# A change to a kernel

A Trainium2 kernel in raw Bass. Each change is traced through the code before it is run; then its result is given, and at the end why.

## The inputs

From the reference program:

~~~python
kernel_name = 'mk_conv_preact_d2_conv_nhwc128_1a0757'
~~~

The reference program's inputs, by name, type and shape:

~~~text
x: float32 [16, 128, 128, 128]
L0_conv_w_qkv: float32 [128, 384]
L0_conv_w_out: float32 [128, 128]
L0_conv_b_out: float32 [128]
L0_conv_g_ln: float32 [1, 1, 1, 128]
L0_conv_b_ln: float32 [1, 1, 1, 128]
L1_conv_A_kernel: float32 [128, 7, 7]
L1_conv_B_kernel: float32 [128, 7, 7]
L1_conv_gate_A_kernel: float32 [128, 7, 7]
L1_conv_gate_B_kernel: float32 [128, 7, 7]
L1_conv_W_out: float32 [128, 128]
L1_conv_b_out: float32 [128]
~~~

## The kernel

This version passes the check below. Parts that the changes do not touch are left out, as marked.

~~~python
from contextlib import ExitStack
import numpy as np
import concourse.bass as bass
from concourse import mybir
F32 = mybir.dt.float32
BF16 = mybir.dt.bfloat16
ALU = mybir.AluOpType
ACT = mybir.ActivationFunctionType
AX = mybir.AxisListType
P = 128
IMGS, HT, WD, C = 16, 128, 128, 128
N = HT * WD
HEADS, DH = 4, 32
GROUP = 4
GN_EPS, LN_EPS, H_EPS = 1e-5, 1e-5, 1e-6
KS = 7
TAPS = KS * KS
STEPS = 8
EXP_MAX = 30.0
A_FREE = 1.0 - 0.5 ** STEPS
TPC = 8
CT = TPC * P
NCH = N // CT
ROWS_CH = CT // WD
BR, BC_ = 16, 8
NP_, NQ = HT // BR, WD // BC_
PADL = 3
QUADS = [(0, 0, 0, 0), (0, 1, 0, 2), (1, 0, 10, 0), (1, 1, 10, 2)]
CB = 4
NBLK = C // CB
GCH = 16
NGRP = C // GCH
BPG = GCH // CB
WCOL = 4 * (BC_ + BC_ - 2)
NCOL = 4 * BC_
NROW = 6
NARROW_J = NROW * BC_
NARROW_K = 64 + NARROW_J
# ... lines 39 to 48 left out
def build(nc, x, w_qkv, w_out0, b_out0, g_ln, b_ln, kB, kGB, kA, kGA, w_out1, b_out1,
          ident_d, group_d, head_d, sel_d, out):
    x1_d = nc.dram_tensor("x1_rows", (IMGS, HT, WD, C), F32).ap()
    x1s_d = nc.dram_tensor("x1_by_block_row", (IMGS, BR, WD, NP_, C), F32).ap()
    x1e_d = nc.dram_tensor("x1_first_column", (IMGS, BR, BC_, NP_, C), F32).ap()
    wide_d = nc.dram_tensor("toeplitz_wide", (NBLK, P, BR * CB * WCOL), BF16).ap()
    narrow_d = nc.dram_tensor("toeplitz_narrow", (NBLK, NARROW_K, NROW * CB * NCOL), BF16).ap()
    corner_d = nc.dram_tensor("corner_factors", (IMGS, C, TAPS), F32).ap()
    norm_d = nc.dram_tensor("norm_rows", (IMGS, 2, C), F32).ap()
    with ExitStack() as whole:
# ... lines 59 to 76 stand in the diff
    def then(self, ins):
        ins.then_inc(self.sem, 1)
        self.n += 1
        self.eng.wait_ge(self.sem, self.n)
def setup(nc, kB, kGB, ident_d, group_d, sel_d, b_ln, wide_d, narrow_d, ident, group, bln_col):
    NB = BR * 2 + 6 * 2
    BANKS = 4
    STORED = 16 * BPG * (len(BANDS) + 2)
    with ExitStack() as ctx:
        sb = lambda n, s, d=F32: ctx.enter_context(nc.sbuf_tensor(n, s, d))
        ps = lambda n, s, d=F32: ctx.enter_context(nc.psum_tensor(n, s, d))
        sem = lambda n: ctx.enter_context(nc.semaphore(n))
# ... lines 89 to 94 left out
        psT = [ps(f"psT{k}", [P, 512]) for k in range(BANKS)]
        s_const = sem("a_const")
# ... lines 97 to 101 left out
        block = ctx.enter_context(nc.Block())
# ... lines 103 to 105 left out
        def evac(eng_copy, j, k, half):
            q, dp, dq, r, c0 = rows[j]
            ns = BC_ - c0
            src = psT[k][:, 0:ns * 4 * GCH].rearrange("p (s m c) -> p c m s", m=4, c=GCH)
            if q < 2:
                dst = wtab[half][:, r, :, q * 32:q * 32 + 4 * ns].rearrange("p c (m s) -> p c m s", m=4)
            else:
                dst = ntab[half][:, q - 2, r - (BR - NROW)].rearrange("p c (m s) -> p c m s", m=4)[:, :, :, c0:]
            return eng_copy(dst, src)
        @block.sync
        def _(sp):
            sp.wait_ge(s_dve, 1)
            for dst, src in ((ident[:], ident_d), (group[:], group_d), (self32[:], sel_d),
                             (taps[0:TAPS, 0, :], kB), (taps[0:TAPS, 1, :], kGB), (bln_col[:], b_ln)):
                sp.dma_start(dst, src).then_inc(s_const, 16)
            with sp.Fori(0, NGRP // 2) as it:
                for half in range(2):
                    for k in range(BANKS):
                        sp.wait_ge(s_tfree[k], it * (2 * NB // BANKS) + (half + 1) * (NB // BANKS))
                    for b in range(BPG):
                        blk = it * (2 * BPG) + half * BPG + b
                        cs = slice(b * CB, (b + 1) * CB)
                        for g, (lo, hi) in enumerate(BANDS):
                            ps_ = slice(g * 32, (g + 1) * 32)
                            sp.dma_start(wide_d[blk, ps_, lo * CB * WCOL:hi * CB * WCOL].rearrange(
                                "p (r e) -> p r e", r=hi - lo),
                                wtab[half][ps_, lo:hi, cs, :].rearrange("p r c e -> p r (c e)")
                            ).then_inc(s_tstored[half], 16)
                        for z, (lo, n) in enumerate(((0, 64), (64, NARROW_J))):
                            sp.dma_start(narrow_d[blk, lo:lo + n].rearrange("p (r e) -> p r e", r=NROW),
                                         ntab[half][0:n, z, :, cs, :].rearrange("p r c e -> p r (c e)")
                                         ).then_inc(s_tstored[half], 16)
            for half in range(2):
                sp.wait_ge(s_tstored[half], STORED * NGRP // 2)
        @block.tensor
        def _(pe):
            pe.wait_ge(s_ready, 1)
            with pe.Fori(0, NGRP) as g:
                for j, (q, dp, dq, r, c0) in enumerate(rows):
                    k = j % BANKS
                    pe.wait_ge(s_tfree[k], g * (NB // BANKS) + j // BANKS)
                    i0 = 21 - (r + 6 - BR * dp)
                    for s in range(c0, BC_):
                        j0 = 13 - (s + 6 - BC_ * dq)
                        mm = nc.tensor.matmul(
                            psT[k][:, (s - c0) * 4 * GCH:(s - c0 + 1) * 4 * GCH],
                            sel[:, j0, i0:i0 + BR, :].rearrange("t i j -> t (i j)"), tap_hl[:, :, bass.ds(g * GCH, GCH)],
                            start=True, stop=True)
                    mm.then_inc(s_trow, 1)
        @block.scalar
        def _(act):
            with act.Fori(0, NGRP // 2) as it:
                for half in range(2):
                    for j in range(1, NB, 2):
                        act.wait_ge(s_trow, it * (2 * NB) + half * NB + j + 1)
                        if j == 1:
                            act.wait_ge(s_tstored[half], it * STORED)
                        evac(nc.scalar.copy, j, j % BANKS, half).then_inc(s_tfree[j % BANKS], 1)
        @block.vector
        def _(dve):
            t = Tally(dve, s_dve)
            t.then(nc.vector.memset(taps[:], 0.0))
            dve.wait_ge(s_const, 16 * NCONST)
            for j0 in range(14):
                t.then(nc.vector.tensor_copy(sel[:, j0], self32[:].rearrange("t (a b) -> t a b", b=ZJ)[:, :, j0:j0 + BC_]))
            t.then(nc.vector.tensor_scalar(taps[:, 0, :], taps[:, 0, :], 0.5, None, ALU.mult))
            t.then(nc.vector.tensor_copy(tap_hl[:, 0:2, :], taps[:]))
            for half in range(2):
                t.then(nc.vector.memset(ntab[half][:].rearrange("p q r c e -> p (q r c e)"), 0.0))
            nc.vector.tensor_tensor(tap_hl[:, 2:4, :], taps[:], tap_hl[:, 0:2, :],
                                    ALU.subtract).then_inc(s_ready, 1)
            with dve.Fori(0, NGRP // 2) as it:
                for half in range(2):
                    for j in range(0, NB, 2):
                        dve.wait_ge(s_trow, it * (2 * NB) + half * NB + j + 1)
                        if j == 0:
                            dve.wait_ge(s_tstored[half], it * STORED)
                        evac(nc.vector.tensor_copy, j, j % BANKS, half).then_inc(s_tfree[j % BANKS], 1)
def norm_scale(nc, dve, t, psG, stat, var, s_stat):
    t.then(nc.vector.tensor_copy(stat[:].rearrange("p a b -> p (a b)"), psG[:, 0:2 * IMGS]))
    t.then(nc.vector.tensor_tensor(var[:], stat[:, 0, :], stat[:, 0, :], ALU.mult))
    ins = nc.vector.tensor_tensor(var[:], stat[:, 1, :], var[:], ALU.subtract)
    ins.then_inc(s_stat, 1)
    dve.wait_ge(s_stat, 1)
    nc.vector.tensor_scalar(var[:], var[:], 0.0, GN_EPS, ALU.max, ALU.add).then_inc(s_stat, 1)
    dve.wait_ge(s_stat, 2)
def layer0(nc, x, w_qkv, w_out0, b_out0, g_ln, head_d, x1_d, x1s_d, x1e_d, ident, group, sums2):
# ... lines 193 to 196 left out
    with ExitStack() as ctx:
        sb = lambda n, s, d=F32: ctx.enter_context(nc.sbuf_tensor(n, s, d))
        ps = lambda n, s, d=F32: ctx.enter_context(nc.psum_tensor(n, s, d))
        sem = lambda n: ctx.enter_context(nc.semaphore(n))
# ... lines 201 to 249 left out
        psO = ps("psProj", [P, CT])
        psC = ps("psCtx", [P, 512])
        psG = ps("psGram", [P, 512])
        s_const = sem("b_const")
# ... lines 254 to 264 left out
        s_st = sem("b_stat_steps")
# ... lines 266 to 302 left out
        block = ctx.enter_context(nc.Block())
# ... lines 304 to 543 left out
        def _(dve):
# ... lines 545 to 604 left out
            def add_up(n, gb):
# ... lines 606 to 611 left out
                nc.vector.scalar_tensor_tensor(acc[:], acc[:], corr[:, m:m + 1], psC[:, 0:C],
                                               ALU.mult, ALU.add).then_inc(acc_done, 1)
            def mean_context(img, gb):
# ... lines 615 to 617 left out
                nc.vector.tensor_scalar(accn[:], acc[:], rk[:], None, ALU.mult).then_inc(s_m, 1)
# ... lines 619 to 626 left out
            def sum_q(n, gb):
# ... lines 628 to 630 left out
                nc.vector.tensor_reduce(qsum[:, m, :], qv, AX.X, ALU.add).then_inc(s_qsum, 1)
                dve.wait_ge(s_qsum, gb)
                nc.vector.reciprocal(qinv[:, m, :], qsum[:, m, :]).then_inc(s_qinv, 1)
            def centre_q(n, gb):
# ... lines 635 to 641 left out
                nc.vector.tensor_tensor(qv, v, mx, ALU.subtract).then_inc(q_subbed, 1)
            def take_gram(img, gc):
                dve.wait_ge(g_done, gc - 2)
                nc.vector.tensor_copy(gsum[:, 0:1], psG[:, C:W1])
                nc.vector.tensor_tensor(gram[:], psG[:, 0:C], ident[:], ALU.mult).then_inc(s_gram, 1)
                dve.wait_ge(s_gram, img * 2 - 1)
                nc.vector.tensor_reduce(gsum[:, 1:2], gram[:], AX.X, ALU.add).then_inc(s_gram, 1)
                dve.wait_ge(s_gram, img * 2)
                at = slice(img - 1, img) if isinstance(img, int) else bass.ds(img - 1, 1)
                nc.vector.tensor_copy(sums2[:, :, at].squeeze(2), gsum[:]).then_inc(g_taken, 1)
            def image(img, steps):
                for n in range(steps):
# ... lines 654 to 660 left out
                    if n == 1 and image_live(img):
                        dve.wait_ge(s_m, img * 7 + 5)
                        nc.vector.tensor_tensor(ctxT[:], psC[:, 256:384], head[:], ALU.mult).then_inc(s_m, 1)
                    if live(img, gc - 2):
                        scale_rows(n, gc)
                    if n == 1 and image_live(img):
                        dve.wait_ge(s_m, img * 7 + 7)
                        dve.wait_ge(o_ready, img * NCH)
                        nc.vector.tensor_tensor(M[:], psC[:, 384:512], brow[:], ALU.add).then_inc(s_mready, 1)
# ... lines 670 to 688 left out
        def _(pool):
            nc.gpsimd.memset(half[:], -0.5).then_inc(s_fill, 1)
            nc.gpsimd.memset(ceps[:], C * LN_EPS).then_inc(s_fill, 1)
            pool.wait_ge(s_fill, 2)
            def image(img, steps):
                for n in range(steps):
                    ga, gb, gc = indices(img, n)
                    if live(img, gc - 2):
                        pool.wait_ge(s_vsum, gc - 1)
                        nc.gpsimd.tensor_tensor(rstd[:, n % 2, :], vsum[:, n % 2, :], ceps[:], ALU.add
                                                ).then_inc(s_rstd1, 1)
                        pool.wait_ge(s_rstd1, gc - 1)
                        nc.gpsimd.tensor_tensor(rstd[:, n % 2, :], rstd[:, n % 2, :], half[:], ALU.pow
                                                ).then_inc(s_rstd, 1)
                    if n == 0 and image_live(img + 1):
                        pool.wait_ge(s_st, (img + 1) * 5 + 4)
                        nc.gpsimd.tensor_tensor(norm[:, 0:1], var[:], half[:, 0:1], ALU.pow).then_inc(s_pow, 1)
                    if live(img, gc - 2):
                        m, owner = (n - 2) % NCH, img if n >= 2 else img - 1
                        pool.wait_ge(s_y, gc - 1)
                        nc.gpsimd.tensor_tensor(y[:], y[:], grow[:].unsqueeze(1).to_broadcast([P, TPC, C]), ALU.mult
                                                ).then_inc(s_yg, 1)
                        pool.wait_ge(s_yg, gc - 1)
                        pool.wait_ge(s_xc[m % 4], owner * (4 * NCH) + m // 4 * 16 + 16)
                        v = xc[m % 4][:, :, 0:C]
                        nc.gpsimd.tensor_tensor(v, v, y[:], ALU.add).then_inc(s_x1, 1)
                    if live(img, gb - 1):
                        pool.wait_ge(s_qinv, gb)
                        k = (n - 1) % 2
                        qv = q[k][:].rearrange("p t (h d) -> p (t h) d", d=DH)
# ... lines 719 to 743 stand in the diff
        bb = sb("bb", [P, 2])
        half = sb("minus_half2", [P, IMGS])
# ... lines 746 to 753 stand in the diff
        s_pow = sem("c_pow")
# ... lines 755 to 786 stand in the diff
            pool.wait_ge(s_pow, 1)
            pool.wait_ge(s_stat, 2)
            nc.gpsimd.tensor_tensor(scale2[:], var[:], half[:], ALU.pow).then_inc(s_pow, 1)
        @block.tensor
        def _(pe):
            pe.wait_ge(s_sums, 1)
            nc.tensor.matmul(psG[:, 0:2 * IMGS], group[:], stat[:].rearrange("p a b -> p (a b)"),
                             start=True, stop=True).then_inc(s_sums, 1)
# ... lines 795 to 829 stand in the diff
            bln = lambda: bln_col[:]
            t.then(nc.vector.tensor_scalar(cross[:], sums2[:, 0, :], bln(), 2.0, ALU.mult, ALU.mult))
            t.then(nc.vector.tensor_tensor(cross[:], sums2[:, 1, :], cross[:], ALU.add))
            t.then(nc.vector.tensor_scalar(bb[:, 0:1], bln(), float(N), None, ALU.mult))
            t.then(nc.vector.tensor_tensor(bb[:, 1:2], bb[:, 0:1], bln(), ALU.mult))
            t.then(nc.vector.tensor_scalar(stat[:, 0, :], sums2[:, 0, :], bb[:, 0:1], None, ALU.add))
            nc.vector.tensor_scalar(stat[:, 1, :], cross[:], bb[:, 1:2], None, ALU.add).then_inc(s_sums, 1)
            dve.wait_ge(s_sums, 2)
            norm_scale(nc, dve, t, psG, stat, var, s_stat)
            dve.wait_ge(s_pow, 2)
            t.then(nc.vector.tensor_scalar(stat[:, 0, :], stat[:, 0, :], bln(), -1.0, ALU.subtract, ALU.mult))
# ... lines 841 to 876 stand in the diff
    WR, NR, DR, CR = 3, 2, 2, 3
    STG, RES = 3, 4
# ... lines 879 to 884 stand in the diff
        sem = lambda n: ctx.enter_context(nc.semaphore(n))
        xhl = [sb(f"xhl{k}", [P, NBLK, 2, MB, CB], BF16) for k in range(2)]
        down = sb("down", [P, DR, 2, P, CB], BF16)
        wide = sb("wide", [P, WR, BR, CB, WCOL], BF16)
        narrow = sb("narrow", [P, NR, NROW, CB, NCOL], BF16)
        stage = [sb(f"stage{k}", [P, NP_, C]) for k in range(STG)]
        ubuf = sb("ubuf", [P, GCH, OP])
        hT = sb("hT", [C, 2, HS * P])
        res = sb("res", [P, RES, BC_ * C])
# ... lines 894 to 898 left out
        psC = [ps(f"psC{k}", [P, CB, 2, P]) for k in range(CR)]
        psH = ps("psH", [C, HS, P])
        psO = ps("psO", [P, HS * C])
        s_const = sem("d_const")
        s_chain = sem("d_chain")
        s_bias = sem("d_bias")
        s_bias_k = sem("d_bias_k")
# ... lines 906 to 911 stand in the diff
        s_wrap = sem("d_wrap")
        s_down = sem("d_down")
# ... lines 914 to 918 left out
        xh_done = sem("d_xh")
# ... lines 920 to 931 left out
        s_added = sem("d_added")
        block = ctx.enter_context(nc.Block())
# ... lines 934 to 939 stand in the diff
        downs = down[:].rearrange("p k a m e -> p (k a m e)").bitcast(F32).rearrange(
            "p (k a q b w) -> p k a q (b w)", k=DR, a=2, q=NQ, w=CW)
        def words(b):
            return xhl[b][:].rearrange("p k a m e -> p (k a m e)").bitcast(F32).rearrange(
                "p (k a q f) -> p k a q f", a=2, k=NBLK, q=NQ + 1)
        def planes(b):
            return xhl[b][:].rearrange("p k a m e -> p (k a m e)").bitcast(F32).rearrange(
                "p (c f) -> p c f", c=C)[:, :, 0:OP]
        def column(st):
            return st // 2 if st % 2 else NQ // 2 + st // 2
# ... lines 950 to 957 stand in the diff
        def wide_before(blk):
            return blk - WR if blk >= WR else (-2, -1, -3)[blk]
        def stage_before(st):
            return st - STG if st >= STG else (-1, -3, -2)[st]
        def uses(n, ring, k):
            return (n - k + ring - 1) // ring
        def known(count):
            return not isinstance(count, int) or count > 0
# ... lines 966 to 968 left out
        def fixes(t):
# ... lines 970 to 978 stand in the diff
                    sp.wait_ge(conv_ready, count)
                for g in (0, 2, 1, 3):
                    lo, hi = BANDS[g]
                    rows = slice(g * 32, (g + 1) * 32)
                    sp.dma_start(wide[rows, blk % WR, lo:hi].rearrange("p r c e -> p (r c e)"),
                                 wide_d[blk, rows, lo * CB * WCOL:hi * CB * WCOL]).then_inc(s_w[blk % WR], 16)
            def load_narrow(img, blk):
                count = img * NBLK + blk - NR + 1
                if known(count):
                    sp.wait_ge(conv_ready, count)
                sp.dma_start(narrow[0:NARROW_K, blk % NR].rearrange("p r c e -> p (r c e)"), narrow_d[blk]
                             ).then_inc(s_n[blk % NR], 16)
            def load_nrow(n):
                count = n * NST
                if known(count):
                    sp.wait_ge(s_normed, count)
# ... lines 995 to 1008 stand in the diff
                    sp.wait_ge(s_fixed, count)
                sp.dma_start(cor[:], corner_d[oi]).then_inc(s_cor, 16)
            def load_res(oi, r):
                k = r % RES
                count = 16 * (oi * (BR // RES) + r // RES)
                if known(count):
                    sp.wait_ge(s_out[k], count)
                src = x1_d[oi, r:HT:BR].rearrange("p (q s) c -> q p (s c)", s=BC_)
                sp.dma_start(res[:, k, :], src).then_inc(s_res[k], 16)
            def store(oi, r):
                sp.wait_ge(s_added, oi * HR + 2 * r + 2)
                dst = out[oi, r:HT:BR].rearrange("p (q s) c -> q p (s c)", s=BC_)
                sp.dma_start(dst, res[:, r % RES, :]).then_inc(s_out[r % RES], 16)
            def image(img, par, has_conv, has_out, has_stage):
# ... lines 1023 to 1026 left out
                for s in range(SLOTS):
                    blk = s // 2
                    if has_conv and s % 2:
# ... lines 1030 to 1033 left out
                        if blk + NR < NBLK:
                            load_narrow(img, blk + NR)
                        elif has_stage:
                            load_narrow(img + 1, blk + NR - NBLK)
                    if has_out and s >= 12 and s % 3 == 0 and s // 3 - 4 < BR:
                        store(img - 1, s // 3 - 4)
                    if has_out and s >= 4 and s % 3 == 1 and s // 3 - 1 < BR:
# ... lines 1041 to 1058 stand in the diff
            image(IMGS - 1, 1, True, True, False)
            image(IMGS, 0, False, True, False)
            for k in range(RES):
                sp.wait_ge(s_out[k], 16 * IMGS * BR // RES)
        @block.gpsimd
        def _(pool):
            def scale_stage(n, st):
# ... lines 1066 to 1073 stand in the diff
                pool.wait_ge(s_chain, 3)
                pool.wait_ge(s_scaled, scaled)
                count = img * NBLK + blk - DR + 1
                if known(count):
                    pool.wait_ge(conv_ready, count)
                if blk == 0:
                    pool.wait_ge(s_wrap, img + 1)
                    pool.wait_ge(xl_done, img * NST + NST)
                if not isinstance(img, int):
                    pool.sem_inc(s_go, 1)
                src, dst = words(par)[:, blk], downs[:, blk % DR]
# ... lines 1085 to 1089 left out
                nc.gpsimd.tensor_copy(dst[hi, :, :, last:], src[lo, :, 1:NQ + 1, 0:CW]).then_inc(s_down, 1)
# ... lines 1091 to 1104 left out
            for blk in range(DR):
                move_down(0, 0, blk, NST)
            image(0, 0, True, False, True)
            with pool.Fori(0, (IMGS - 2) // 2) as it:
                image(it * 2 + 1, 1, True, True, True)
                image(it * 2 + 2, 0, True, True, True)
# ... lines 1111 to 1116 stand in the diff
            TERMS = ((0, 0), (0, 1), (1, 0))
            def conv_wide(img, par, blk, ci):
                dst = psC[blk % CR][:, ci].rearrange("p v (r s) -> p r v s", s=BC_)
                tab = wide[:, blk % WR, :, ci, :]
# ... lines 1121 to 1129 left out
            def conv_narrow(blk, ci):
                dst = psC[blk % CR][:, ci].rearrange("p v (r s) -> p r v s", s=BC_)[:, BR - NROW:]
# ... lines 1132 to 1136 left out
            def conv_first(img, par, blk):
                if blk == 0:
                    pe.wait_ge(xh_done, img * NST + NST)
                    pe.wait_ge(xl_done, img * NST + NST)
                    pe.wait_ge(s_wrap, img + 1)
                count = img * NBLK + wide_before(blk) + 1
                if known(count):
                    pe.wait_ge(s_prod, count)
                k = blk % WR
                pe.wait_ge(s_w[k], img * (64 * uses(NBLK, WR, k)) + 64 * (blk // WR + 1))
                for ci in range(0, CB, 2):
                    conv_wide(img, par, blk, ci)
            def conv_second(img, par, blk):
                pe.wait_ge(s_n[blk % NR], img * (16 * NBLK // NR) + 16 * (blk // NR + 1))
# ... lines 1151 to 1157 left out
            def turn(oi, par, t):
                if t == 0:
                    pe.wait_ge(h_done, oi * NGRP + NGRP)
                count = oi * HR + t
                if known(count):
                    pe.wait_ge(ht_evac, count)
# ... lines 1164 to 1167 left out
            def project(oi, t):
# ... lines 1169 to 1171 left out
                count = oi * HR + t
                if known(count):
                    pe.wait_ge(s_added, count)
# ... lines 1175 to 1180 left out
            def image(img, par, has_conv, has_out, has_stage):
                for s in range(SLOTS):
# ... lines 1183 to 1186 left out
                    t = row_at(s)
                    if has_out and t >= 2:
                        project(img - 1, t - 2)
# ... lines 1190 to 1195 stand in the diff
            image(IMGS - 1, 1, True, True, False)
            image(IMGS, 0, False, True, False)
        @block.scalar
        def _(act):
            def high_stage(n, par, st, old):
# ... lines 1201 to 1207 stand in the diff
                nc.scalar.activation(dst, psC[blk % CR][:, :, 1, :], ACT.Tanh, scale=0.5).then_inc(th_done, 1)
            def expo(img, g):
                act.wait_ge(s_expo, img * NGRP + g + 1)
                nc.scalar.activation(uflat, uflat, ACT.Exp).then_inc(s_exp, 1)
            def logarithm(img, g):
                act.wait_ge(s_exp, img * NGRP + g + 1)
                nc.scalar.activation(uflat, uflat, ACT.Ln, bias=1.0).then_inc(s_ln, 1)
            def evacuate(oi, t):
                act.wait_ge(ht_ready, oi * HR + t + 1)
                count = oi * HR + max(t - 1, 0)
                if known(count):
                    act.wait_ge(o_ready, count)
                nc.scalar.activation(hT[:, t % 2, :], psH[:].rearrange("p s m -> p (s m)"), ACT.Copy,
                                     bias=A_FREE * H_EPS, scale=A_FREE).then_inc(ht_evac, 1)
            def image(img, par, has_conv, has_out, has_stage):
                for s in range(SLOTS):
                    blk, g = s // 2, s // 2 // BPG
                    if s % 2:
# ... lines 1226 to 1229 left out
                        if blk == 0 and has_out:
                            expo(img - 1, NGRP - 1)
                    elif blk % BPG == 1:
                        if g and has_conv:
                            logarithm(img, g - 1)
                        if g == 0 and has_out:
# ... lines 1236 to 1245 stand in the diff
                image(it * 2 + 2, 0, True, True, True)
            image(IMGS - 1, 1, True, True, False)
            image(IMGS, 0, False, True, False)
        @block.vector
        def _(dve):
# ... lines 1251 to 1256 left out
            dve.wait_ge(s_const, 48)
            t_.then(nc.vector.tensor_tensor(bias, bias, bl, ALU.add))
            for i in range(3):
                ins = nc.vector.tensor_copy(bias3[:, i, :], bias)
                if i == 2:
                    t_.then(ins)
                else:
                    ins.then_inc(s_bias, 1)
                    dve.wait_ge(s_bias, i + 1)
# ... lines 1266 to 1277 stand in the diff
                v = words(par)
                nc.vector.tensor_copy(v[:, :, :, NQ, :], v[:, :, :, 0, :]).then_inc(s_wrap, 1)
            def product(img, par, blk):
                dve.wait_ge(th_done, img * NBLK + blk + 1)
                tb = planes(par)[:, blk * CB:(blk + 1) * CB]
                nc.vector.scalar_tensor_tensor(tb, tb, 1.0, psC[blk % CR][:, :, 0, :], ALU.add, ALU.mult).then_inc(s_prod, 1)
# ... lines 1284 to 1291 left out
            def fix(oi, t):
# ... lines 1293 to 1297 left out
                v = hT[:, t % 2, :].rearrange("p (s m) -> p s m", m=P)
                at = (NQ - 1) * NP_ + pr if side else pr
# ... lines 1300 to 1305 stand in the diff
                dve.wait_ge(s_res[k], 16 * (oi * (BR // RES)) + 16 * (r // RES + 1))
                part = res[:, k, (t % 2) * HS * C:(t % 2 + 1) * HS * C]
                nc.vector.tensor_tensor(part, psO[:], part, ALU.add).then_inc(s_added, 1)
            def image(img, par, has_conv, has_out, has_stage):
                for s in range(SLOTS):
# ... lines 1311 to 1323 left out
                    if has_out and 0 <= row_at(s - 1) < HR and row_at(s - 1) // 2 in FIX:
                        fix(img - 1, row_at(s - 1))
                    if has_stage and s >= 6 and s % 3 == 0 and s // 3 - 2 < NST:
                        shift_stage(img + 1, s // 3 - 2)
                    if has_stage and s >= 10 and s % 3 == 1 and s // 3 - 3 < NST:
# ... lines 1329 to 1334 stand in the diff
            for st in range(NST):
                shift_stage(0, st)
                low_stage(0, 0, st)
# ... lines 1338 to 1369 left out
~~~

## The check

Each version is built for the chip and then run in the instruction-level simulator with its race detector on. The run must end, and the outputs must be finite and agree with the reference within bounds. A version can fail by a data race, a semaphore race, a deadlock, NaN or inf, wrong values, a read of memory that it has not written, or a refusal by the build. The simulator fills memory that was never written with NaN and refuses most reads of bytes that still belong to an earlier tile.

## Change 1, to the kernel above

~~~diff
--- before.py
+++ after.py
@@ -59,18 +59,19 @@
         def keep(name, shape, dt=F32):
             return whole.enter_context(nc.sbuf_tensor(name, shape, dt))
         ident = keep("ident", [P, P])
+        scale2 = keep("scale2", [P, IMGS])
+        shift2 = keep("shift2", [P, IMGS])
         with ExitStack() as early:
             def hold(name, shape):
                 return early.enter_context(nc.sbuf_tensor(name, shape, F32))
             group = hold("group", [P, P])
             bln_col = hold("bln_col", [P, 1])
-            scale2 = hold("scale2", [P, IMGS])
-            shift2 = hold("shift2", [P, IMGS])
             sums2 = hold("sums2", [P, 2, IMGS])
             setup(nc, kB, kGB, ident_d, group_d, sel_d, b_ln, wide_d, narrow_d, ident, group, bln_col)
             layer0(nc, x, w_qkv, w_out0, b_out0, g_ln, head_d, x1_d, x1s_d, x1e_d, ident, group, sums2)
-            corner_block(nc, kA, kGA, x1_d, norm_d, corner_d, ident, group, bln_col, sums2, scale2, shift2)
-        layer1(nc, w_out1, b_out1, b_ln, x1_d, x1s_d, x1e_d, wide_d, narrow_d, norm_d, corner_d, ident, out)
+            norm_block(nc, norm_d, ident, group, bln_col, sums2, scale2, shift2)
+        layer1(nc, w_out1, b_out1, b_ln, kA, kGA, x1_d, x1s_d, x1e_d, wide_d, narrow_d, norm_d, corner_d, ident,
+               scale2, shift2, out)
 class Tally:
     def __init__(self, eng, sem):
         self.eng, self.sem, self.n = eng, sem, 0
@@ -719,25 +720,11 @@
                         iv = qinv[:, k, :].unsqueeze(2).to_broadcast([P, TPC * HEADS, DH])
                         nc.gpsimd.tensor_tensor(qv, qv, iv, ALU.mult).then_inc(s_qn, 1)
             all_images(pool, image)
-def corner_block(nc, kA, kGA, x1_d, norm_d, corner_d, ident, group, bln_col, sums2, scale2, shift2):
-    HW_ = KS - 1
-    WIN = 2 * HW_ + 1
-    LO, HI = HW_ * WIN, (HW_ + 1) * WIN
-    PIECES = [(0, WD - HW_, HW_), (HW_, 0, KS)]
+def norm_block(nc, norm_d, ident, group, bln_col, sums2, scale2, shift2):
     with ExitStack() as ctx:
         sb = lambda n, s, d=F32: ctx.enter_context(nc.sbuf_tensor(n, s, d))
         ps = lambda n, s, d=F32: ctx.enter_context(nc.psum_tensor(n, s, d))
         sem = lambda n: ctx.enter_context(nc.semaphore(n))
-        tok = sb("tok", [P, 2, 2, C])
-        win = sb("win", [C, WIN, WIN, IMGS])
-        gate = sb("gate", [C, KS, KS, IMGS])
-        a = sb("a", [C, KS, KS, IMGS])
-        cpow = sb("cpow", [C, KS, KS, IMGS])
-        cp1 = sb("cp1", [C, KS, KS, IMGS])
-        corner = sb("corner", [C, KS, KS, IMGS])
-        factors = sb("factors", [C, IMGS, TAPS])
-        ka = sb("ka", [C, TAPS])
-        kga = sb("kga", [C, TAPS])
         stat = sb("stat2", [P, 2, IMGS])
         var = sb("var2", [P, IMGS])
         cross = sb("cross", [P, IMGS])
@@ -746,8 +733,6 @@
         rows = sb("norm_rows_sb", [IMGS, 2, C])
         psG = ps("psG2", [P, 512])
         psR = ps("psR", [P, 2, 128])
-        psT = [ps(f"psTok{k}", [P, 2, P]) for k in range(2)]
-        s_const = sem("c_const")
         s_chain = sem("c_chain")
         s_sums = sem("c_sums")
         s_stat = sem("c_stat")
@@ -755,32 +740,12 @@
         s_norm = sem("c_norm_ready")
         s_rows = sem("c_rows")
         s_rout = sem("c_rows_out")
-        s_factors = sem("c_factors")
-        s_tok = [sem(f"c_tok{k}") for k in range(2)]
-        s_turned = sem("c_turned")
-        s_win = [sem(f"c_win{k}") for k in range(2)]
-        s_gate = sem("c_gate")
-        s_sig = sem("c_sigmoids")
         block = ctx.enter_context(nc.Block())
         @block.sync
         def _(sp):
-            sp.dma_start(ka[:], kA).then_inc(s_const, 16)
-            sp.dma_start(kga[:], kGA).then_inc(s_const, 16)
-            for pair in range(IMGS // 2):
-                for k in range(2):
-                    sp.wait_ge(s_win[k], pair * 4)
-                    im = x1_d[pair * 2 + k]
-                    for a, r, nr in ((0, HT - HW_, HW_), (1, 0, KS)):
-                        at = 0
-                        for _, c0, nj in PIECES:
-                            sp.dma_start(tok[at:at + nr * nj, k, a, :], im[r:r + nr, c0:c0 + nj, :]
-                                         ).then_inc(s_tok[k], 16)
-                            at += nr * nj
             sp.wait_ge(s_rows, 2)
             sp.dma_start(norm_d, rows[:]).then_inc(s_rout, 16)
-            sp.wait_ge(s_factors, 1)
-            sp.dma_start(corner_d.rearrange("i c e -> c i e"), factors[:]).then_inc(s_rout, 16)
-            sp.wait_ge(s_rout, 32)
+            sp.wait_ge(s_rout, 16)
         @block.gpsimd
         def _(pool):
             nc.gpsimd.memset(half[:], -0.5).then_inc(s_pow, 1)
@@ -795,35 +760,6 @@
             pe.wait_ge(s_norm, 1)
             nc.tensor.transpose(psR[0:IMGS, 0, :], scale2[:], ident[:])
             nc.tensor.transpose(psR[0:IMGS, 1, :], shift2[:], ident[:]).then_inc(s_rows, 1)
-            for pair in range(IMGS // 2):
-                for k in range(2):
-                    pe.wait_ge(s_tok[k], pair * 64 + 64)
-                    pe.wait_ge(s_win[k], pair * 4)
-                    nc.tensor.transpose(psT[k][:, 0, 0:LO], tok[0:LO, k, 0, :], ident[0:LO, 0:LO])
-                    nc.tensor.transpose(psT[k][:, 1, 0:HI], tok[0:HI, k, 1, :], ident[0:HI, 0:HI]
-                                        ).then_inc(s_turned, 1)
-        @block.scalar
-        def _(act):
-            act.wait_ge(s_norm, 1)
-            for pair in range(IMGS // 2):
-                for k in range(2):
-                    img = pair * 2 + k
-                    act.wait_ge(s_turned, pair * 2 + k + 1)
-                    for half_, rows_, nr in ((0, slice(0, HW_), HW_), (1, slice(HW_, WIN), KS)):
-                        at = 0
-                        for col, _, ncol in PIECES:
-                            cols = slice(col, col + ncol)
-                            src = psT[k][:, half_, at:at + nr * ncol].rearrange("p (r c) -> p r c", c=ncol)
-                            nc.scalar.activation(win[:, rows_, cols, img], src, ACT.Identity,
-                                                 bias=shift2[:, img:img + 1], scale=scale2[:, img:img + 1]
-                                                 ).then_inc(s_win[k], 1)
-                            at += nr * ncol
-            flat = lambda z: z[:].rearrange("p a b i -> p (a b i)")
-            act.wait_ge(s_gate, TAPS)
-            nc.scalar.activation(flat(gate), flat(gate), ACT.Sigmoid).then_inc(s_sig, 1)
-            act.wait_ge(s_gate, TAPS + 1)
-            nc.scalar.activation(flat(cpow), flat(a), ACT.Sigmoid, scale=-1.0).then_inc(s_sig, 1)
-            nc.scalar.activation(flat(corner), flat(a), ACT.Sigmoid).then_inc(s_sig, 1)
         @block.vector
         def _(dve):
             t = Tally(dve, s_chain)
@@ -841,36 +777,8 @@
             nc.vector.tensor_tensor(shift2[:], stat[:, 0, :], scale2[:], ALU.mult).then_inc(s_norm, 1)
             dve.wait_ge(s_rows, 1)
             nc.vector.tensor_copy(rows[:], psR[0:IMGS, :, :]).then_inc(s_rows, 1)
-            dve.wait_ge(s_const, 32)
-            for k in range(2):
-                dve.wait_ge(s_win[k], 4 * (IMGS // 2))
-            for u in range(KS):
-                for v in range(KS):
-                    i = u * KS + v
-                    src = win[:, HW_ - u:HW_ - u + KS, HW_ - v:HW_ - v + KS, :].rearrange("p a b i -> p a (b i)")
-                    dst = gate[:].rearrange("p a b i -> p a (b i)")
-                    if i == 0:
-                        ins = nc.vector.tensor_scalar(dst, src, kga[:, 0:1], None, ALU.mult)
-                    else:
-                        dve.wait_ge(s_gate, i)
-                        ins = nc.vector.scalar_tensor_tensor(dst, src, kga[:, i:i + 1], dst, ALU.mult, ALU.add)
-                    ins.then_inc(s_gate, 1)
-            f3 = lambda z: z[:].rearrange("p a b i -> p (a b) i")
-            dve.wait_ge(s_sig, 1)
-            nc.vector.tensor_tensor(f3(a), f3(gate), ka[:].unsqueeze(2).to_broadcast([C, TAPS, IMGS]),
-                                    ALU.mult).then_inc(s_gate, 1)
-            dve.wait_ge(s_sig, 3)
-            flat = lambda z: z[:].rearrange("p a b i -> p (a b i)")
-            for i in range(3):
-                t.then(nc.vector.tensor_scalar(flat(cp1), flat(cpow), 1.0, 1.0 if i else 1.0 / A_FREE,
-                                               ALU.add, ALU.mult))
-                if i == 2:
-                    nc.vector.tensor_tensor(factors[:].rearrange("p i e -> p e i"), f3(corner), f3(cp1), ALU.mult
-                                            ).then_inc(s_factors, 1)
-                else:
-                    t.then(nc.vector.tensor_tensor(flat(corner), flat(corner), flat(cp1), ALU.mult))
-                    t.then(nc.vector.tensor_tensor(flat(cpow), flat(cpow), flat(cpow), ALU.mult))
-def layer1(nc, w_out1, b_out1, b_ln, x1_d, x1s_d, x1e_d, wide_d, narrow_d, norm_d, corner_d, ident, out):
+def layer1(nc, w_out1, b_out1, b_ln, kA, kGA, x1_d, x1s_d, x1e_d, wide_d, narrow_d, norm_d, corner_d, ident,
+           scale2, shift2, out):
     MB = (NQ + 1) * NP_
     NST = NQ
     SLOTS = 2 * NBLK
@@ -879,6 +787,12 @@
     HR = 2 * BR
     HS = BC_ // 2
     OP = BR * BC_
+    TOK = 4
+    TAP0 = 6
+    HW_ = KS - 1
+    WIN = 2 * HW_ + 1
+    LO, HI = HW_ * WIN, (HW_ + 1) * WIN
+    PIECES = [(0, WD - HW_, HW_), (HW_, 0, KS)]
     with ExitStack() as ctx:
         sb = lambda n, s, d=F32: ctx.enter_context(nc.sbuf_tensor(n, s, d))
         ps = lambda n, s, d=F32: ctx.enter_context(nc.psum_tensor(n, s, d))
@@ -906,6 +820,16 @@
         s_w = [sem(f"d_wide{k}") for k in range(WR)]
         s_n = [sem(f"d_narrow{k}") for k in range(NR)]
         s_st = [sem(f"d_stage{k}") for k in range(STG)]
+        s_first = [sem(f"d_first_stage{st}") for st in range(NST)]
+        s_taps = sem("d_corner_taps")
+        s_tok = [sem(f"d_token{k}") for k in range(TOK)]
+        s_turned = [sem(f"d_token_turned{k}") for k in range(TOK)]
+        s_win = [sem(f"d_window{k}") for k in range(TOK)]
+        s_gate = sem("d_corner_gate")
+        s_sig = sem("d_corner_sigmoids")
+        s_poly = sem("d_corner_powers")
+        s_factors = sem("d_corner_ready")
+        s_cout = sem("d_corner_stored")
         s_turn = sem("d_stage_begun")
         s_nrow = sem("d_nrow")
         s_cor = sem("d_corner")
@@ -934,6 +858,24 @@
         uflat = ubuf[:].rearrange("p z f -> p (z f)")
         bias, bl = uflat[0:1, 0:C], uflat[0:1, C:2 * C]
         bias3 = uflat.bitcast(BF16)[0:1, 4 * C:7 * C].rearrange("p (a c) -> p a c", a=3)
+        early_stage = xhl[1][:].rearrange("p k a m e -> p (k a m e)").bitcast(F32)
+        def stage_of(n, st):
+            if isinstance(n, int) and n == 0:
+                return early_stage[:, st * NP_ * C:(st + 1) * NP_ * C].rearrange("p (b c) -> p b c", c=C)
+            return stage[st % STG][:]
+        resf = res[:].rearrange("p r f -> p (r f)")
+        NW, NF = WIN * WIN * IMGS, TAPS * IMGS
+        win = resf[:, 0:NW].rearrange("p (a b i) -> p a b i", a=WIN, b=WIN)
+        gatef = resf[:, NW:NW + NF]
+        gate_view = gatef.rearrange("p (a f) -> p a f", a=KS)
+        ka = resf[:, NW + NF:NW + NF + TAPS]
+        kga = resf[:, NW + NF + TAPS:NW + NF + 2 * TAPS]
+        cpow, corner, cp1 = (resf[:, z * NF:(z + 1) * NF] for z in range(3))
+        factors = gatef.rearrange("p (i e) -> p i e", e=TAPS)
+        tok = hT[:].rearrange("p a f -> p (a f)").rearrange("p (k a c) -> p k a c", k=TOK, a=2)
+        def psT(k):
+            v = (psH[:].rearrange("p s m -> p (s m)") if k < 2 else psO[:]).rearrange("p (k a m) -> p k a m", k=2, a=2)
+            return v[:, k % 2]
         FIX = {HT - 3 + y - (NP_ - 1) * BR if y < 3 else y - 3: (NP_ - 1 if y < 3 else 0, y) for y in range(KS)}
         NFIX = 2 * len(FIX)
         CW = CB // 2
@@ -950,8 +892,8 @@
         def half_of(b, a, st):
             q = column(st)
             return xhl[b][:, :, a, q * NP_:(q + 1) * NP_, :].rearrange("p k b e -> p b k e")
-        def rows_of(st):
-            return stage[st % STG][:].rearrange("p b (k e) -> p b k e", e=CB)
+        def rows_of(n, st):
+            return stage_of(n, st).rearrange("p b (k e) -> p b k e", e=CB)
         ROW_AT = {6 + 3 * t // 2: t for t in range(HR + 2)}
         def row_at(s):
             return ROW_AT[s] if s in ROW_AT else -1
@@ -970,9 +912,6 @@
             return sum(1 for z in range(t + 1) if z // 2 in FIX)
         @block.sync
         def _(sp):
-            for dst, src in ((w[:], w_out1), (bias, b_out1.partition_broadcast(1)),
-                             (bl, b_ln.rearrange("c o -> o c"))):
-                sp.dma_start(dst, src).then_inc(s_const, 16)
             def load_wide(img, blk):
                 count = img * NBLK + wide_before(blk) + 1
                 if known(count):
@@ -995,14 +934,26 @@
                 sp.dma_start(nrow[:], norm_d[n].partition_broadcast(P)).then_inc(s_nrow, 16)
             def load_stage(n, st):
                 k, q = st % STG, column(st)
+                first = isinstance(n, int) and n == 0
                 count = n * NST + stage_before(st) + 1
-                if known(count):
+                if not first:
                     sp.wait_ge(xl_done, count)
                 if not isinstance(n, int) and column(st) == 0:
                     sp.sem_inc(s_turn, 1)
                 src = x1s_d[n, :, q * BC_ - PADL:(q + 1) * BC_ - PADL] if q else x1e_d[n]
-                sp.dma_start(stage[k][:].rearrange("p b c -> p (b c)"), src.rearrange("i j p c -> i j (p c)")
-                             ).then_inc(s_st[k], 16)
+                sp.dma_start(stage_of(n, st).rearrange("p b c -> p (b c)"), src.rearrange("i j p c -> i j (p c)")
+                             ).then_inc(s_first[st] if first else s_st[k], 16)
+            def load_tokens(i):
+                k = i % TOK
+                if i >= TOK:
+                    sp.wait_ge(s_win[k], i // TOK * 4)
+                im = x1_d[i]
+                for a, r, nr in ((0, HT - HW_, HW_), (1, 0, KS)):
+                    at = 0
+                    for _, c0, nj in PIECES:
+                        sp.dma_start(tok[at:at + nr * nj, k, a, :], im[r:r + nr, c0:c0 + nj, :]
+                                     ).then_inc(s_tok[k], 16)
+                        at += nr * nj
             def load_corner(oi):
                 count = oi * NFIX
                 if known(count):
@@ -1041,18 +992,31 @@
                         load_res(img - 1, s // 3 - 1)
                     if has_stage and s >= 2 and s % 3 == 2 and s // 3 < NST:
                         load_stage(img + 1, s // 3)
+            load_nrow(0)
+            for st in range(4):
+                load_stage(0, st)
+            for dst, src in ((w[:], w_out1), (bias, b_out1.partition_broadcast(1)),
+                             (bl, b_ln.rearrange("c o -> o c"))):
+                sp.dma_start(dst, src).then_inc(s_const, 16)
+            sp.dma_start(ka, kA).then_inc(s_taps, 16)
+            sp.dma_start(kga, kGA).then_inc(s_taps, 16)
+            for st in range(4, NST):
+                load_stage(0, st)
+                if st % 4 == 0:
+                    load_tokens(st // 4 - 1)
             sp.wait_ge(s_chain, 9)
             for i in range(3):
                 sp.dma_start(bias_k[i:i + 1, 0, :], bias3[:, i, :]).then_inc(s_bias_k, 16)
-            load_nrow(0)
-            for st in range(NST):
-                load_stage(0, st)
-                if st == STG:
-                    for blk in range(WR):
-                        load_wide(0, blk)
-                    for blk in range(NR):
-                        load_narrow(0, blk)
+            for blk in range(WR):
+                load_wide(0, blk)
+            for blk in range(NR):
+                load_narrow(0, blk)
+            for i in range(3, IMGS):
+                load_tokens(i)
             image(0, 0, True, False, True)
+            sp.wait_ge(s_factors, 1)
+            sp.dma_start(corner_d.rearrange("i c e -> c i e"), factors).then_inc(s_cout, 16)
+            sp.wait_ge(s_cout, 16)
             with sp.Fori(0, (IMGS - 2) // 2) as it:
                 image(it * 2 + 1, 1, True, True, True)
                 image(it * 2 + 2, 0, True, True, True)
@@ -1066,8 +1030,11 @@
                 if st == 0:
                     pool.wait_ge(s_nrow, n * 16 + 16)
                 k = st % STG
-                pool.wait_ge(s_st[k], n * (16 * uses(NST, STG, k)) + 16 * (st // STG + 1))
-                v = stage[k][:]
+                if isinstance(n, int) and n == 0:
+                    pool.wait_ge(s_first[st], 16)
+                else:
+                    pool.wait_ge(s_st[k], (n - 1) * (16 * uses(NST, STG, k)) + 16 * (st // STG + 1))
+                v = stage_of(n, st)
                 nc.gpsimd.tensor_tensor(v, v, nrow[:, 0:1, :].to_broadcast([P, NP_, C]),
                                         ALU.mult).then_inc(s_scaled, 1)
             def move_down(img, par, blk, scaled):
@@ -1111,6 +1078,13 @@
             image(IMGS - 1, 1, True, True, False)
         @block.tensor
         def _(pe):
+            for i in range(IMGS):
+                k = i % TOK
+                pe.wait_ge(s_tok[k], i // TOK * 64 + 64)
+                if i >= TOK:
+                    pe.wait_ge(s_win[k], i // TOK * 4)
+                nc.tensor.transpose(psT(k)[:, 0, 0:LO], tok[0:LO, k, 0, :], ident[0:LO, 0:LO])
+                nc.tensor.transpose(psT(k)[:, 1, 0:HI], tok[0:HI, k, 1, :], ident[0:HI, 0:HI]).then_inc(s_turned[k], 1)
             pe.wait_ge(s_const, 48)
             pe.wait_ge(s_chain, 9)
             pe.wait_ge(s_bias_k, 48)
@@ -1190,6 +1164,8 @@
                     if has_out and 0 <= t < HR:
                         turn(img - 1, 1 - par, t)
             image(0, 0, True, False, True)
+            for k in range(TOK):
+                pe.wait_ge(s_win[k], 4 * (IMGS // TOK))
             with pe.Fori(0, (IMGS - 2) // 2) as it:
                 image(it * 2 + 1, 1, True, True, True)
                 image(it * 2 + 2, 0, True, True, True)
@@ -1201,7 +1177,7 @@
                 act.wait_ge(s_normed, n * NST + st + 1)
                 if old:
                     act.wait_ge(ht_ready, (n - 2) * HR + 2 * st + 2)
-                nc.scalar.copy(half_of(par, 0, st), rows_of(st)).then_inc(xh_done, 1)
+                nc.scalar.copy(half_of(par, 0, st), rows_of(n, st)).then_inc(xh_done, 1)
             def gate(img, par, blk):
                 act.wait_ge(conv_ready, img * NBLK + blk + 1)
                 dst = planes(par)[:, blk * CB:(blk + 1) * CB]
@@ -1236,10 +1212,31 @@
                             logarithm(img - 1, NGRP - 1)
                     if has_out and 0 <= row_at(s) < HR:
                         evacuate(img - 1, row_at(s))
+                    if not has_out and has_stage and s == TAP0 + TAPS:
+                        act.wait_ge(s_gate, TAPS)
+                        nc.scalar.activation(gatef, gatef, ACT.Sigmoid).then_inc(s_sig, 1)
+                    if not has_out and has_stage and s == TAP0 + TAPS + 1:
+                        act.wait_ge(s_gate, TAPS + 1)
+                        nc.scalar.activation(cpow, gatef, ACT.Sigmoid, scale=-1.0).then_inc(s_sig, 1)
+                        nc.scalar.activation(corner, gatef, ACT.Sigmoid).then_inc(s_sig, 1)
                     if has_stage and s >= 8 and s % 3 == 2 and s // 3 - 2 < NST:
                         high_stage(img + 1, 1 - par, s // 3 - 2, has_out)
+            def window(i):
+                k = i % TOK
+                act.wait_ge(s_turned[k], i // TOK + 1)
+                for half_, rows_, nr in ((0, slice(0, HW_), HW_), (1, slice(HW_, WIN), KS)):
+                    at = 0
+                    for col, _, ncol in PIECES:
+                        src = psT(k)[:, half_, at:at + nr * ncol].rearrange("p (r c) -> p r c", c=ncol)
+                        nc.scalar.activation(win[:, rows_, col:col + ncol, i], src, ACT.Identity,
+                                             bias=shift2[:, i:i + 1], scale=scale2[:, i:i + 1]).then_inc(s_win[k], 1)
+                        at += nr * ncol
             for st in range(NST):
                 high_stage(0, 0, st, False)
+                if st >= 4:
+                    window(st - 4)
+            for i in range(NST - 4, IMGS):
+                window(i)
             image(0, 0, True, False, True)
             with act.Fori(0, (IMGS - 2) // 2) as it:
                 image(it * 2 + 1, 1, True, True, True)
@@ -1266,12 +1263,12 @@
                     t_.then(nc.vector.tensor_tensor(bias, bias, bias3[:, i, :], ALU.subtract))
             def shift_stage(n, st):
                 dve.wait_ge(s_scaled, n * NST + st + 1)
-                v = stage[st % STG][:]
+                v = stage_of(n, st)
                 nc.vector.tensor_tensor(v, v, nrow[:, 1:2, :].to_broadcast([P, NP_, C]),
                                         ALU.add).then_inc(s_normed, 1)
             def low_stage(n, par, st):
                 dve.wait_ge(xh_done, n * NST + st + 1)
-                nc.vector.tensor_tensor(half_of(par, 1, st), rows_of(st), half_of(par, 0, st), ALU.subtract
+                nc.vector.tensor_tensor(half_of(par, 1, st), rows_of(n, st), half_of(par, 0, st), ALU.subtract
                                         ).then_inc(xl_done, 1)
             def wrap_stage(n, par):
                 dve.wait_ge(xl_done, n * NST + NST)
@@ -1300,6 +1297,35 @@
                 v = v[:, 1:, at] if side else v[:, :, at]
                 k = cor[:, yy * KS:yy * KS + 3] if side else cor[:, yy * KS + 3:yy * KS + 7]
                 nc.vector.tensor_tensor(v, v, k, ALU.mult).then_inc(s_fixed, 1)
+            def tap(i):
+                u, v = i // KS, i % KS
+                src = win[:, HW_ - u:HW_ - u + KS, HW_ - v:HW_ - v + KS, :].rearrange("p a b i -> p a (b i)")
+                if i == 0:
+                    dve.wait_ge(s_taps, 32)
+                    for k in range(TOK):
+                        dve.wait_ge(s_win[k], 4 * (IMGS // TOK))
+                    ins = nc.vector.tensor_scalar(gate_view, src, kga[:, 0:1], None, ALU.mult)
+                else:
+                    dve.wait_ge(s_gate, i)
+                    ins = nc.vector.scalar_tensor_tensor(gate_view, src, kga[:, i:i + 1], gate_view, ALU.mult, ALU.add)
+                ins.then_inc(s_gate, 1)
+            def amplitude():
+                dve.wait_ge(s_sig, 1)
+                f = gatef.rearrange("p (e i) -> p e i", i=IMGS)
+                nc.vector.tensor_tensor(f, f, ka.unsqueeze(2).to_broadcast([C, TAPS, IMGS]), ALU.mult
+                                        ).then_inc(s_gate, 1)
+            def power(i):
+                dve.wait_ge(s_sig, 3)
+                dve.wait_ge(s_poly, 3 * i)
+                nc.vector.tensor_scalar(cp1, cpow, 1.0, 1.0 if i else 1.0 / A_FREE, ALU.add, ALU.mult).then_inc(s_poly, 1)
+                dve.wait_ge(s_poly, 3 * i + 1)
+                if i == 2:
+                    f = lambda z: z.rearrange("p (e i) -> p e i", i=IMGS)
+                    nc.vector.tensor_tensor(factors.rearrange("p i e -> p e i"), f(corner), f(cp1), ALU.mult
+                                            ).then_inc(s_factors, 1)
+                else:
+                    nc.vector.tensor_tensor(corner, corner, cp1, ALU.mult).then_inc(s_poly, 1)
+                    nc.vector.tensor_tensor(cpow, cpow, cpow, ALU.mult).then_inc(s_poly, 1)
             def add(oi, t):
                 r, k = t // 2, t // 2 % RES
                 dve.wait_ge(o_ready, oi * HR + t + 1)
@@ -1329,6 +1355,13 @@
                         low_stage(img + 1, 1 - par, s // 3 - 3)
                     if has_stage and s == 56:
                         wrap_stage(img + 1, 1 - par)
+                    if not has_out and has_stage:
+                        if TAP0 <= s < TAP0 + TAPS:
+                            tap(s - TAP0)
+                        if s == TAP0 + TAPS + 1:
+                            amplitude()
+                        if TAP0 + TAPS + 3 <= s < TAP0 + TAPS + 6:
+                            power(s - TAP0 - TAPS - 3)
                 if has_conv:
                     product(img, par, NBLK - 1)
                     exponent(img, par, NGRP - 1)
~~~

### Trace

1. The hunks in order.
- `scale2`, `shift2` move from `early` to `whole`; `corner_block` shrinks to `norm_block`, losing the corner buffers, `psT`, and `s_tok`, `s_win`, `s_gate`, `s_sig`, `s_factors`.
- `layer1` gains TOK=4, TAP0=6, LO=78, HI=91, 16 `s_first` semaphores and the corner semaphores.
- Aliases: `early_stage` on `xhl[1]`; `win`, `gatef`, `ka`, `kga`, `cpow`, `corner`, `cp1`, `factors` on `res`; `tok` on `hT`; `psT(k)` on `psH` (k=0,1) and `psO` (k=2,3).
- SP: `load_stage` drops its wait for image 0; `load_tokens` is new; the prologue is reordered; `factors` is stored after image 0.
- Pool, ACT and DVE use `stage_of`; the `s_st` count uses `n - 1`.
- PE: 16 pairs of transposes first, `s_win` waits after image 0.
- ACT: `window`, three sigmoids. DVE: `tap`, `amplitude`, `power`.

2. Sizes. `xhl[1]` holds 32×2×136×4 bf16 = 17408 fp32 per partition; 16 stages of 8×128 need 16384. `res` holds 4096 fp32: NW=2704, NF=784, `gatef` ends at 3488, `kga` at 3586. `cpow`, `corner`, `cp1` fill 0 to 2352, inside `win`. `hT` is 2×512 = 4×2×128, matching `tok`. SBUF grows by 128 bytes per partition.

3. `norm_block`. The removed waits are `s_const` 32, `s_win`, `s_tok`, `s_gate`, `s_sig`, `s_factors` and ACT's `s_norm`, each with its users. `s_rout` gets one DMA and is waited at 16. `scale2` is written before the transposes behind `s_norm`, and SP's final wait follows both.

4. PSUM banks. `psH` is `[C, HS, P]` = 512 fp32 = 2 KiB, one bank; `psO` is `[P, HS * C]`, also one bank. `psT(0)` is columns 0 to 255 of `psH` and `psT(1)` columns 256 to 511. Slots 0 and 1 therefore share a bank, as do slots 2 and 3. The removed code gave each slot its own tensor, `ps(f"psTok{k}", [P, 2, P])`, in `corner_block`.

5. Is PE kept out of that bank while ACT reads it? PE's loop, by trip:
- i=0: waits `s_tok[0]` ≥ 64, writes `psH` columns 0:78 and 128:219, increments `s_turned[0]`.
- i=1: waits `s_tok[1]` ≥ 64 only, as `if i >= TOK` is false; writes `psH` columns 256:334 and 384:475.
- i=4: waits `s_tok[0]` ≥ 128 and `s_win[0]` ≥ 4, that is `window(0)`; writes slot 0. Nothing on PE up to this trip names `s_win[1]`.
- i=5: waits `s_win[1]` ≥ 4; `window(4)` in the same bank is not waited for.
- i=15: waits `s_win[3]` ≥ 12, `window(11)`; `window(14)` reads the other half of `psO`.

ACT's `window(i)` waits only `act.wait_ge(s_turned[k], i // TOK + 1)`, for its own slot. So `window(0)` reads `psH` with no order against the transposes of i=1. Indirect chains: `window(0)` follows `high_stage(0, 0, 4)`, which depends on Pool, DVE and the stage DMAs, none of which waits on PE in the printed lines. `load_tokens(1)` has no wait, so i=1 does not follow `window(0)` either. For i=4, `load_tokens(4)` waits `s_win[0]` ≥ 4, again not `window(1)`. The outputs span all 128 partitions, so all four quadrants are shared. The Trainium skill, "PSUM — Partial Sum Buffer", states that a TensorE write and a ScalarE read on one bank and quadrant at once raise a collision error even at disjoint columns, and that the guard must be by bank, not by address. The pairs (PE i=1, `window(0)`), (PE i=4, `window(1)`), (PE i=3, `window(2)`) and their successors are unordered in one bank. This is a bank conflict.

6. Does the timing separate the first pair? Tokens 1 are issued after stage 8's load, while `window(0)` runs after stage 4 is normalised. Either may come first, and no semaphore decides. From token 3 on, SP, PE and ACT run as a tight pipeline, where PE writes slot 0 for i=4 just as ACT moves on from `window(0)`, so overlap is likely as well as permitted.

7. Token semaphores. Four DMAs share `s_tok[k]` and only the full 64 per round is waited; the next round is issued after `s_win[k]` ≥ 4·round, which follows PE's wait. `s_win[k]` ≥ 4 counts four ACT increments of a single window; the next window on that slot needs PE, which waits for that count first. Totals are 16 per slot, as `4 * (IMGS // TOK)` says. Partition offsets in `tok` are 0, 36 and 0, 42, ending at 78 and 91, equal to LO and HI.

8. Deadlock in the prologue? ACT runs `window(0)` to `window(11)` beside stages 4 to 15, then 12 to 15. `window(3)` needs `load_tokens(3)`, behind `sp.wait_ge(s_chain, 9)`. DVE's printed bias chain needs `s_const` ≥ 48, issued earlier, and precedes its stage loop; lines 1251 to 1256 are left out. All 16 stage loads are issued before that wait and `load_wide(0, blk)` has counts -1, 0, -2, so no wait is emitted. `load_tokens(4)` needs `window(0)`, reachable after stage 4. No cycle appears.

9. Image 1 staging. `load_stage(1, 0)` waits `xl_done` ≥ 16, `load_stage(1, 1)` ≥ 14. Pool waits `s_st[0]` ≥ 0·96 + 16 for n=1, st=0, and 96 + 16 for n=2; image 0 no longer increments `s_st`, so the counts agree. `high_stage(1, 1, 0)` overwrites `xhl[1]`, which held `early_stage`: it waits `s_normed` ≥ 17, which follows the load that waited `xl_done` ≥ 16, the last reader. `low_stage` follows through `xh_done`.

10. Corner chain. `tap(0)` at slot 6 waits all windows and `s_taps` ≥ 32; `tap(48)` at slot 54 brings `s_gate` to 49. ACT's sigmoid at 55 waits 49; `amplitude` at 56 waits `s_sig` ≥ 1 and makes 50; ACT at 56 waits 50 before `cpow` overwrites `win`. `power` runs at 58, 59, 60, below SLOTS=64, with `s_poly` waits 0/1, 3/4, 6/7; three increments per round give 3, 6, then 7. `factors` overwrites `gatef` after `s_sig` ≥ 3 and does not overlap its inputs.

11. Hand-back of aliases. `load_res` and `load_corner` come after `sp.wait_ge(s_cout, 16)`. PE's `turn` and `project` follow the four `s_win` waits at 16. `evacuate` writes `hT` after `ht_ready`, which follows those PE waits and so the transposes' reads of `tok`. These close.

12. Weighing. Byte-level ordering, counts and sizes hold wherever the lines are printed. The open fault is step 5: two slots in one PSUM bank guarded per slot, unordered on every schedule and met in the `layer1` prologue, first as PE's i=1 write against `window(0)` in `psH`. A pass would need the detector to compare addresses only. The forecast is a data race of the PSUM bank conflict kind.

Verdict before the run: it fails with a data race (chance of passing: 27 in 100).

### Result

The version failed with a data race.

~~~text
PsumBankConflict: PSUM bank conflict (core 0): Activation READ(psH) and the earlier PE WRITE(psH) both use PSUM bank 6, partitions 0-31, and nothing orders them: the earlier instruction is PE instruction #17911 and engine Activation is only synchronized with PE instructions through #17909.
Prior Instruction I-17816 :  PE Matmult out=[dt.float32@psH_set+384:[[512, 128], [1, 91]]] in=[dt.float32@ident_set:[[128, 91], [1, 91]], dt.float32@hT_set+384:[[1024, 91], [1, 128]]] start_tensor_calc=True stop_tensor_calc=True is_transpose=True tile_size=(128, 128) tile_position=(0, 0)  update:S[d_token_turned1]++1
Current Instruction I-25073 : ACT Activation wait:S[d_token_turned0]>=1 out=[dt.float32@res_set:[[4096, 128], [208, 6], [16, 6]]] in=[dt.float32@psH_set:[[512, 128], [1, 36]], dt.float32@shift2_set:[[16, 128], [1, 1]], dt.float32@scale2_set:[[16, 128], [1, 1]], 0] func=ActivationFunctionType.Identity  update:S[d_window0]++1
~~~

## Trying a fix

Step 5 found this fault. The message pairs `window(0)`, whose read of psH waits only for d_token_turned0, with the PE write of i=1 at `psH_set+384`, which updates d_token_turned1: bank 6, no order. A repair must give consecutive images different banks and guard each reuse.

~~~diff
--- before.py
+++ after.py
@@ -875,6 +875,6 @@
         tok = hT[:].rearrange("p a f -> p (a f)").rearrange("p (k a c) -> p k a c", k=TOK, a=2)
         def psT(k):
-            v = (psH[:].rearrange("p s m -> p (s m)") if k < 2 else psO[:]).rearrange("p (k a m) -> p k a m", k=2, a=2)
-            return v[:, k % 2]
+            v = (psO[:] if k % 2 else psH[:].rearrange("p s m -> p (s m)")).rearrange("p (k a m) -> p k a m", k=2, a=2)
+            return v[:, k // 2]
         FIX = {HT - 3 + y - (NP_ - 1) * BR if y < 3 else y - 3: (NP_ - 1 if y < 3 else 0, y) for y in range(KS)}
         NFIX = 2 * len(FIX)
@@ -1082,6 +1082,6 @@
                 k = i % TOK
                 pe.wait_ge(s_tok[k], i // TOK * 64 + 64)
-                if i >= TOK:
-                    pe.wait_ge(s_win[k], i // TOK * 4)
+                if i >= 2:
+                    pe.wait_ge(s_win[(i - 2) % TOK], (i - 2) // TOK * 4 + 4)
                 nc.tensor.transpose(psT(k)[:, 0, 0:LO], tok[0:LO, k, 0, :], ident[0:LO, 0:LO])
                 nc.tensor.transpose(psT(k)[:, 1, 0:HI], tok[0:HI, k, 1, :], ident[0:HI, 0:HI]).then_inc(s_turned[k], 1)
~~~

Even images now use `psH` and odd ones `psO`. PE writes image i only after `window(i - 2)`, the last reader of that bank, and waited for `window(i - 4)` two trips earlier. The next increment of the semaphore waited on needs a later PE trip. ACT's windows need only earlier trips and stages, so no cycle appears. Buffers and totals stay. The risk is a later fault in the aliases on `res`, `hT` or `xhl[1]` that the first stop hid. Chance of passing: 85 in 100.

The patched version passed the check.

The run confirms that the race detector finds no unordered pair left in `psH` and `psO`; the patched version was not run on a chip. It is a cure: even and odd images have separate banks, and each reuse waits for its reader. It gives up the transposes' reach of four images ahead of ACT, now two. "A repair must give consecutive images different banks" is false: the old slots with a wait for `window(i - 1)` would also order them. No other printed place needs mending.

## Why change 1 failed

The rule that decides the case comes from the Trainium skill, "PSUM — Partial Sum Buffer": guard by bank and quadrant, not by address. Before the change each slot had its own tensor, `ps(f"psTok{k}", [P, 2, P])`, and that version passed the check with waits per slot.

That page says an overlap on a chip raises a collision error and returns wrong data to the reader; whether these two overlap in time on a chip was not tested.

The trace in hindsight. Step 5 decided it, on the bank sizes of step 4. The doubt of step 12 is settled: the detector compares banks.

Step 3 is false in "The removed waits are": the list omits `s_turned`, from `act.wait_ge(s_turned, pair * 2 + k + 1)`. Step 6 overstates the timing in "just as ACT moves on from `window(0)`": PE's i=4 also waits `s_tok[0]` ≥ 128, so the four DMAs of `load_tokens(4)`, issued after `window(0)`, come between, and the likely overlap is not shown.

Steps 5, 8 and 11 rest partly on left-out lines: the start of DVE's block, Pool's calls of `scale_stage`, the call of `load_corner` and the bodies of `turn` and `project`. The later pairs of step 5 were not reported. In the patched version i=1 and `window(0)` are in different banks, as are i=4 and `window(1)`, and i=3 and `window(2)`.

To carry over. When per-slot PSUM tensors are replaced by slices of one tensor, compute each slice's bank (512 fp32 columns). Slots that share a bank and a quadrant need an order across slots, since waits per slot alone can leave a TensorE write and a ScalarE read unordered there.
